# Row-tiled adapter matmuls over two PSUM banks, with a new PSUM set assignment, four-way reduction and per-half waits

A Trainium2 kernel in raw Bass, reviewed for correctness before it was run.

## The reference

~~~python
import numpy as np
import jax
import jax.numpy as jnp
def _softmax(x, axis=-1):
    return jax.nn.softmax(x, axis=axis)
def _gelu(x):
    return jax.nn.gelu(x, approximate=True)
def _silu(x):
    return jax.nn.silu(x)
def _sigmoid(x):
    return jax.nn.sigmoid(x)
def _layernorm(x, axis=-1, eps=1e-05):
    m = jnp.mean(x, axis=axis, keepdims=True)
    v = jnp.var(x, axis=axis, keepdims=True)
    return (x - m) / jnp.sqrt(v + eps)
def _scatter_add(tgt, idx, src, axis=0):
    return tgt.at[idx].add(src)
def _segment_sum(src, seg, n):
    return jax.ops.segment_sum(src, seg, n)
kernel_name = 'mk_adaln_ffn_d1_seqx_r4_86e2f0'
def setup_inputs(seed: int=0):
    np.random.seed(seed)
    _w = jnp.asarray
    def _rec_inputs():
        import jax
        import jax.numpy as jnp
        _rk = jax.random.key(seed)
        x = -7.109e-05 + 0.9999 * jax.random.normal(jax.random.fold_in(_rk, 1), (8, 256, 1024), jnp.float32)
        _lenS = 256 - jax.random.randint(jax.random.fold_in(_rk, 7), (8,), 0, max(1, 256 // 4) + 1, jnp.int32)
        _lenS2 = 256 - jax.random.randint(jax.random.fold_in(_rk, 8), (8,), 0, max(1, 256 // 4) + 1, jnp.int32)
        itok_B_0_15 = jax.random.randint(jax.random.fold_in(_rk, 11), (8,), 0, 16, jnp.int32)
        return (x, itok_B_0_15)
    x, itok_B_0_15 = _rec_inputs()
    def _L0_cond_setup():
        import jax, jax.numpy as jnp
        import numpy as np
        MAX_LORAS = 16
        IN, OUT = (1024, 1024)
        B, S = (8, 512)
        key = jax.random.key(seed)
        k1, k2, k3 = jax.random.split(key, 3)
        x = jax.random.normal(k1, (B, S, IN), dtype=jnp.float32)
        adapter_ids = jax.random.randint(k2, (B,), 0, MAX_LORAS)
        weight = jax.random.normal(k3, (MAX_LORAS, OUT, IN), dtype=jnp.float32) * 0.02
        return {'x': x, 'adapter_ids': adapter_ids, 'weight': weight}
    _L0_cond_all = _L0_cond_setup()
    _L0_cond_in = {k: v for k, v in _L0_cond_all.items() if k in ('weight',)}
    del _L0_cond_all
    def _L0_ffn_setup():
        import jax, jax.numpy as jnp
        import numpy as np
        B, L, H, Dh, M = (4, 512, 16, 64, 256)
        D = H * Dh
        key = jax.random.key(seed)
        kx, ku, kd, kp = jax.random.split(key, 4)
        x = jax.random.normal(kx, (B, L, D), dtype=jnp.float32)
        up = jax.random.normal(ku, (H, Dh, M), dtype=jnp.float32)
        down = jax.random.normal(kd, (H, M, Dh), dtype=jnp.float32)
        perm = jax.random.permutation(kp, D)
        return {'x': x, 'up': up, 'down': down, 'perm': perm}
    _L0_ffn_all = _L0_ffn_setup()
    _L0_ffn_in = {k: v for k, v in _L0_ffn_all.items() if k in ('up', 'down', 'perm')}
    del _L0_ffn_all
    return {'x': x, 'itok_B_0_15': itok_B_0_15, 'L0_cond_weight': _L0_cond_in['weight'], 'L0_ffn_up': _L0_ffn_in['up'], 'L0_ffn_down': _L0_ffn_in['down'], 'L0_ffn_perm': _L0_ffn_in['perm']}
def reference(x, itok_B_0_15, L0_cond_weight, L0_ffn_up, L0_ffn_down, L0_ffn_perm):
    import jax
    import jax.numpy as jnp
    def _L0_cond_ref(x, adapter_ids, weight):
        import jax, jax.numpy as jnp
        import numpy as np
        MAX_LORAS = 16
        IN, OUT = (1024, 1024)
        B, S = (8, 512)
        w = weight[adapter_ids]
        return jnp.einsum('bsi,boi->bso', x, w)
    def _L0_ffn_ref(x, up, down, perm):
        import jax, jax.numpy as jnp
        import numpy as np
        B, L, H, Dh, M = (4, 512, 16, 64, 256)
        D = H * Dh
        b, l, Dm = x.shape
        h, d = (up.shape[0], up.shape[1])
        unperm = jnp.argsort(perm)
        t = x.reshape(b * l, Dm)
        t = t[:, perm]
        t = t.reshape(b * l, h, d)
        t = jnp.einsum('bhd,hdm->bhm', t, up)
        t = jax.nn.gelu(t, approximate=False)
        t = jnp.einsum('bhm,hmd->bhd', t, down)
        t = t.reshape(b * l, h * d)
        t = t[:, unperm]
        out = t.reshape(b, l, Dm)
        return out
    x = x + _L0_ffn_ref(_L0_cond_ref(x, itok_B_0_15, L0_cond_weight), L0_ffn_up, L0_ffn_down, L0_ffn_perm)
    return x
_drawn_inputs = setup_inputs
def setup_inputs(seed=0):
    import zlib
    import numpy as np
    out = dict(_drawn_inputs(seed))
    spreads = {}
    factors = {}
    for name, (base, spread) in spreads.items():
        noise = np.random.default_rng([zlib.crc32(name.encode()), seed]).standard_normal(out[name].shape)
        drawn = base * np.exp(spread * noise) if base else spread * noise
        out[name] = jnp.asarray(drawn.astype(out[name].dtype))
    for name, factor in factors.items():
        out[name] = (out[name] * factor).astype(out[name].dtype)
    return out
~~~

## The kernel before

This version passed the check below.

~~~python
from contextlib import ExitStack
import numpy as np
import concourse.bass as bass
from concourse import mybir
F32 = mybir.dt.float32
F32R = mybir.dt.float32r
I32 = mybir.dt.int32
ALU = mybir.AluOpType
ACT = mybir.ActivationFunctionType
P = 128
B, S, D = 8, 256, 1024
NW = 16
H, DH, M = 16, 64, 256
KT = D // P
OU = 256
OT = OU // P
LPB = D // OU
BC = 2
CH = B // BC
TOK = BC * S
LU = BC * LPB
FU = H // 2
MT = M // P
HALF = KT // 2
NL = B * LPB
NF = CH * FU
FIRST = [(0, 1), (1, 3), (3, 5), (5, KT)]
PIECES = len(FIRST)
X_BY_ACT = 3
X_AHEAD = 3
HALF_PIECE = 2
LAST_PAIR = 1
APART = 1
WARM = 11
WRAW, WS, XS = 4, 2, 2
YS, TG, SS, HS, XR = 4, 6, 2, 4, 9
PAIR, QUAD, LEAD = 2, 4, 2
QUADS = NL // QUAD
PAIRS = NF // PAIR
BLOCKS = QUADS - LEAD - 1
TURNS = 2 * BLOCKS - 1
UP_QUAD, UP_UNITS = 2, (0, 1)
UP_HEADS = FU // len(UP_UNITS)
UP_AFTER, DOWN_AFTER = 7, 9
LATE = NF // 2
LATE_BLOCKS = {3: (0, 1), 4: (2, 3, 4, 5, 6, 7)}
SPLIT_BLOCKS = (FU - 2, FU - 1)
def build(nc, x_cols, x_rows, x_late, w, up, down, perm, ids, out_rows, out_late):
    y_rows = nc.dram_tensor("y_rows", [CH * D, TOK], F32, kind="Internal").ap()
    ctx = ExitStack()
    with ctx:
        def sb(name, shape, dt):
            return ctx.enter_context(nc.sbuf_tensor(name, shape, dt))
        def pb(name, shape):
            return ctx.enter_context(nc.psum_tensor(name, shape, F32))
        def sem(name):
            return ctx.enter_context(nc.semaphore(name))
        table = sb("table", [P, 1], F32)
        idx = sb("idx", [P, CH, FU], I32)
        idx_late = sb("idx_late", [P, 2, FU], I32)
        w_raw = sb("w_raw", [P, WRAW, KT, OU], F32)
        w_hi = sb("w_hi", [P, WS, KT, OU], F32R)
        w_lo = sb("w_lo", [P, WS, KT, OU], F32R)
        x_raw = sb("x_raw", [P, KT, S], F32)
        x_pair = sb("x_pair", [P, XS, KT, 2, S], F32R)
        x_hi, x_lo = x_pair[:, :, :, 0, :], x_pair[:, :, :, 1, :]
        up_hi = sb("up_hi", [P, FU, M], F32R)
        up_lo = sb("up_lo", [P, FU, M], F32R)
        down_sb = sb("down_sb", [P, H, MT, DH], F32)
        y_out = sb("y_out", [P, YS, OT, S], F32)
        t_raw = sb("t_raw", [P, TG, TOK], F32)
        t_hi = sb("t_hi", [P, SS, TOK], F32R)
        t_lo = sb("t_lo", [P, SS, TOK], F32R)
        hidden = sb("hidden", [P, HS, MT, 2, TOK], F32)
        rows = sb("rows", [P, XR, TOK], F32)
        ones = rows[:, 0, 0:P]
        late_rows = w_raw.rearrange("p w k o -> p (w k o)").rearrange("p (f t) -> p f t", t=2 * TOK)
        up_raw = hidden[:, 0, :, :, :].rearrange("p m h t -> p (m h t)").rearrange("p (f m) -> p f m", f=FU)
        ps = [pb(f"ps{i}", [P, 2, TOK]) for i in range(4)]
        perm_in = sem("perm_in")
        first_w_in = [[sem(f"first_w_in{g}_{n}") for n in range(PIECES)] for g in range(PAIR)]
        first_x_in = [sem(f"first_x_in{n}") for n in range(PIECES)]
        w_in = [sem(f"w_in{i}") for i in range(WRAW)]
        third_w_in = [sem(f"third_w_in{n}") for n in range(2)]
        x_in = sem("x_in")
        up_in = sem("up_in")
        down_in = sem("down_in")
        y_parked = [sem(f"y_parked{i}") for i in range(YS)]
        t_in = [sem(f"t_in{i}") for i in range(TG)]
        rows_in = [sem(f"rows_in{i}") for i in range(XR)]
        late_rows_in = [sem(f"late_rows_in{i}") for i in range(FU)]
        out_written = [sem(f"out_written{i}") for i in range(XR)]
        late_out_written = sem("late_out_written")
        ones_set = sem("ones_set")
        first_w_hi = [sem(f"first_w_hi{g}") for g in range(PAIR)]
        first_w_lo = [sem(f"first_w_lo{g}") for g in range(PAIR)]
        first_x_hi = sem("first_x_hi")
        first_x_lo = sem("first_x_lo")
        idx_ready = sem("idx_ready")
        w_hi_done = sem("w_hi_done")
        w_lo_done = sem("w_lo_done")
        x_hi_done = sem("x_hi_done")
        x_lo_done = sem("x_lo_done")
        up_hi_done = sem("up_hi_done")
        up_lo_done = sem("up_lo_done")
        first_half_done = sem("first_half_done")
        lora_done = sem("lora_done")
        y_summed = sem("y_summed")
        t_hi_done = sem("t_hi_done")
        t_lo_done = sem("t_lo_done")
        up_done = sem("up_done")
        gelu_done = sem("gelu_done")
        down_done = sem("down_done")
        added = sem("added")
        block = ctx.enter_context(nc.Block(no_gpsimd_drain=True))
        def late_half(f):
            return slice(f // FU % 2 * TOK, (f // FU % 2 + 1) * TOK)
        def row_place(f):
            return late_rows[:, f % FU, late_half(f)] if f >= LATE else rows[:, f % XR, :]
        def lora_of(q):
            return range(QUAD * q, QUAD * (q + 1)) if q < QUADS else range(0)
        def block_behind(q):
            return q - LEAD if 0 <= q - LEAD < BLOCKS else None
        def up_set(f):
            p = f // PAIR
            if p < TURNS:
                return ((p + 1) // 2 + 1 - p % 2 + f) % 2
            return (p - TURNS + BLOCKS + f) % 2
        def units(p):
            return range(PAIR * p, PAIR * (p + 1)) if 0 <= p < PAIRS else range(0)
        def up_banks(f, m):
            return ps[2 * up_set(f) + m]
        def down_bank(f):
            p = f // PAIR
            if p < TURNS - 1:
                return ps[2 * ((p // 2 + 1) % 2) + p % 2][:, f % 2, :]
            return ps[2 * ((p + 1 - TURNS + BLOCKS) % 2)][:, f % 2, :]
        def y_bank(g, o):
            q = g // QUAD
            return ps[2 * ((q + g % QUAD // 2 + (q == LEAD)) % 2) + g % 2][:, o, :].rearrange("p (c s) -> p c s", c=2)
        def token_parts(f):
            return (slice(0, S), slice(S, TOK)) if f == NF - 1 else (slice(0, TOK),)
        def down_place(f, n):
            if n == 1:
                return ps[LAST_PAIR][:, 0, 0:S]
            return down_bank(f)[:, token_parts(f)[0]]
        def w_landed(g):
            return 16 * (g // WRAW + (g % WRAW > PAIR))
        @block.sync
        def _(sp):
            def adapter_of(b):
                return sp.value_load(ids[0:1, b:b + 1], min_val=0, max_val=NW - 1)
            def w_rows(adapter, i, k):
                return w[bass.ds(adapter * LPB + i, 1), :, k, :].rearrange("a p k o -> (a p) k o")
            def load_third_w(adapter):
                for n in range(2):
                    k = slice(n * HALF, (n + 1) * HALF)
                    sp.dma_start(w_raw[:, PAIR, k, :], w_rows(adapter, PAIR, k)).then_inc(third_w_in[n], 16)
            def load_w(g, adapter):
                if WRAW <= g < WRAW + PAIR:
                    sp.wait_ge(first_w_lo[g - WRAW], PIECES)
                elif g >= WRAW + PAIR:
                    sp.wait_ge(w_lo_done, 2 * (g - WRAW - PAIR + 1))
                sp.dma_start(w_raw[:, g % WRAW, :, :], w_rows(adapter, g % LPB, slice(0, KT))).then_inc(w_in[g % WRAW], 16)
            def load_x(b):
                if b == 1:
                    sp.wait_ge(first_x_lo, PIECES)
                else:
                    sp.wait_ge(x_lo_done, b - 1)
                sp.dma_start(x_raw[:, :, :], x_cols[b, :, 0:KT, :]).then_inc(x_in, 16)
            adapter = adapter_of(0)
            def load_first_w(g, n):
                k = slice(*FIRST[n])
                sp.dma_start(w_raw[:, g, k, :], w_rows(adapter, g, k)).then_inc(first_w_in[g][n], 16)
            for n in range(PIECES):
                load_first_w(0, n)
                if n + 1 >= X_BY_ACT and n + 1 < PIECES:
                    k = slice(*FIRST[n + 1])
                    sp.dma_start(x_raw[:, k, :], x_cols[0, :, k, :]).then_inc(first_x_in[n + 1], 16)
                load_first_w(1, n)
            load_third_w(adapter)
            for g in range(PAIR + 1, NL):
                if g % LPB == 0:
                    adapter = adapter_of(g // LPB)
                load_w(g, adapter)
                if g % LPB == 3 and g // LPB + 1 < B:
                    load_x(g // LPB + 1)
                if g == UP_AFTER:
                    sp.dma_start(up_raw[:, :, :], up).then_inc(up_in, 16)
                if g == DOWN_AFTER:
                    sp.dma_start(down_sb[:, :, :, :], down).then_inc(down_in, 16)
        @block.gpsimd
        def _(pool):
            pool.dma_start(idx[:, 0, :], perm).then_inc(perm_in, 16)
            pool.wait_ge(perm_in, 16)
            for chunk in range(1, CH):
                nc.gpsimd.tensor_scalar(idx[:, chunk, :], idx[:, 0, :], D * chunk, None, ALU.add).then_inc(idx_ready, 1)
            for half in range(2):
                nc.gpsimd.tensor_scalar(idx_late[:, half, :], idx[:, 0, :], 2, half, ALU.mult, ALU.add).then_inc(idx_ready, 1)
            pool.wait_ge(idx_ready, CH - 1 + 2)
            def rows_of(f):
                return bass.IndirectOffsetOnAxis(ap=idx[:, f // FU, f % FU:f % FU + 1], axis=0)
            def gather_t(f):
                chunk = f // FU
                if f % FU == 0:
                    for s in range(YS):
                        pool.wait_ge(y_parked[s], 16 * (LU // YS) * (chunk + 1))
                if f >= TG:
                    pool.wait_ge(t_lo_done, f - TG + 1)
                nc.gpsimd.indirect_dma_start(t_raw[:, f % TG, :], None, y_rows[0:D * (chunk + 1), :],
                                             rows_of(f)).then_inc(t_in[f % TG], 16)
            def gather_rows(f):
                if f >= XR:
                    pool.wait_ge(out_written[f % XR], 16 * (f // XR))
                nc.gpsimd.indirect_dma_start(row_place(f), None, x_rows, rows_of(f)).then_inc(rows_in[f % XR], 16)
            def block_rows(b):
                return bass.IndirectOffsetOnAxis(ap=idx[:, 0, b:b + 1], axis=0)
            def gather_late_rows(b):
                g = NL - WRAW + b // 2
                pool.wait_ge(w_lo_done, 2 * (g - PAIR + 1))
                nc.gpsimd.indirect_dma_start(late_rows[:, b, :], None, x_late, block_rows(b)).then_inc(late_rows_in[b], 16)
            def scatter(f):
                pool.wait_ge(added, f + 1)
                nc.gpsimd.indirect_dma_start(out_rows, rows_of(f), row_place(f), None).then_inc(out_written[f % XR], 16)
            def scatter_late(f):
                if f % FU in SPLIT_BLOCKS or f >= NF - FU:
                    pool.wait_ge(added, f + 1)
                if f % FU in SPLIT_BLOCKS:
                    half = bass.IndirectOffsetOnAxis(ap=idx_late[:, f // FU % 2, f % FU:f % FU + 1], axis=0)
                    nc.gpsimd.indirect_dma_start(out_late.rearrange("d (h t) -> (d h) t", h=2), half, row_place(f),
                                                 None).then_inc(late_out_written, 16)
                elif f >= NF - FU:
                    nc.gpsimd.indirect_dma_start(out_late, block_rows(f % FU), late_rows[:, f % FU, :],
                                                 None).then_inc(late_out_written, 16)
            def gather_t_pair(p):
                for f in units(p):
                    if f < NF:
                        gather_t(f)
            def scatter_pair(p):
                for f in units(p):
                    if f < LATE:
                        scatter(f)
                    else:
                        scatter_late(f)
            gather_t_pair(0)
            for f in range(3):
                gather_rows(f)
            gather_t_pair(1)
            gather_t_pair(2)
            for k in range(BLOCKS):
                if k > 0:
                    gather_t_pair(2 * k + 2)
                    scatter_pair(2 * k - 2)
                gather_t_pair(2 * k + 3)
                if k > 0:
                    scatter_pair(2 * k - 1)
                pool.wait_ge(lora_done, OT * (QUAD * (k + LEAD + 1) + 1))
                for f in range(4 * k + 3, 4 * k + 7):
                    if f < LATE:
                        gather_rows(f)
                for b in LATE_BLOCKS.get(k, ()):
                    gather_late_rows(b)
            for p in range(2 * BLOCKS + 2, PAIRS + 4):
                gather_t_pair(p)
                scatter_pair(p - 4)
            for s in range(XR):
                pool.wait_ge(out_written[s], 16 * ((LATE - 1 - s) // XR + 1))
            pool.wait_ge(late_out_written, 16 * (FU + len(SPLIT_BLOCKS)))
        @block.scalar
        def _(act):
            def third_w_high(n):
                act.wait_ge(third_w_in[n], 16)
                if n == 0:
                    act.wait_ge(first_half_done, 1)
                else:
                    act.wait_ge(lora_done, OT)
                k = slice(n * HALF, (n + 1) * HALF)
                nc.scalar.activation(w_hi[:, PAIR % WS, k, :], w_raw[:, PAIR, k, :], ACT.Copy).then_inc(w_hi_done, 1)
            def w_high(g):
                act.wait_ge(w_in[g % WRAW], w_landed(g))
                act.wait_ge(lora_done, OT * (g - WS + 1))
                for n in range(2):
                    k = slice(n * HALF, (n + 1) * HALF)
                    nc.scalar.activation(w_hi[:, g % WS, k, :], w_raw[:, g % WRAW, k, :], ACT.Copy).then_inc(w_hi_done, 1)
            def x_high(b):
                act.wait_ge(x_in, 16 * b)
                if b >= XS:
                    act.wait_ge(lora_done, OT * LPB * (b - XS + 1))
                nc.scalar.activation(x_hi[:, b % XS, :, :], x_raw[:, :, :], ACT.Copy).then_inc(x_hi_done, 1)
            def up_high(n):
                f = slice(n * UP_HEADS, (n + 1) * UP_HEADS)
                act.wait_ge(up_in, 16)
                nc.scalar.activation(up_hi[:, f, :], up_raw[:, f, :], ACT.Copy).then_inc(up_hi_done, 1)
            def y_park(g):
                row = (g // LU) * D + (g % LPB) * OU
                tok = (g // LPB % BC) * S
                act.wait_ge(y_summed, OT * (g + 1))
                act.dma_start(y_rows[row:row + OU, tok:tok + S].rearrange("(o p) s -> p o s", o=OT),
                              y_out[:, g % YS, :, :]).then_inc(y_parked[g % YS], 16)
            def t_high(f):
                act.wait_ge(t_in[f % TG], 16 * (f // TG + 1))
                if f >= SS:
                    act.wait_ge(up_done, MT * (f - SS + 1))
                nc.scalar.activation(t_hi[:, f % SS, :], t_raw[:, f % TG, :], ACT.Copy).then_inc(t_hi_done, 1)
            def gelu(f):
                if f == 0:
                    act.wait_ge(up_lo_done, len(UP_UNITS))
                if f >= HS:
                    act.wait_ge(down_done, f - HS + 1)
                for m in range(MT):
                    act.wait_ge(up_done, MT * f + m + 1)
                    nc.scalar.activation(hidden[:, f % HS, m, :, :], up_banks(f, m)[:, :, :], ACT.Gelu).then_inc(gelu_done, 1)
            for n in range(X_BY_ACT):
                k = slice(*FIRST[n])
                act.dma_start(x_raw[:, k, :], x_cols[0, :, k, :]).then_inc(first_x_in[n], 16)
            def first_x_high(n):
                k = slice(*FIRST[n])
                act.wait_ge(first_x_in[n], 16)
                nc.scalar.activation(x_hi[:, 0, k, :], x_raw[:, k, :], ACT.Copy).then_inc(first_x_hi, 1)
            def first_w_high(g, n):
                k = slice(*FIRST[n])
                act.wait_ge(first_w_in[g][n], 16)
                nc.scalar.activation(w_hi[:, g, k, :], w_raw[:, g, k, :], ACT.Copy).then_inc(first_w_hi[g], 1)
            act.wait_ge(ones_set, 1)
            nc.scalar.activation(table[:, :], ones[:, 0:1], ACT.Gelu)
            for n in range(X_AHEAD):
                first_x_high(n)
            for n in range(PIECES):
                if n >= X_AHEAD:
                    first_x_high(n)
                for g in range(PAIR):
                    first_w_high(g, n)
            for n in range(2):
                third_w_high(n)
            w_high(PAIR + 1)
            for q in range(QUADS):
                k = block_behind(q)
                for g in lora_of(q):
                    if q > LEAD and g % QUAD == 0:
                        for f in units(2 * (q - LEAD) - 1):
                            t_high(f)
                    if g % QUAD == (0 if q > LEAD else 2) and q + 1 < B:
                        x_high(q + 1)
                    if q == LEAD and g % QUAD == 2:
                        for f in units(0):
                            t_high(f)
                    if g % QUAD < 3 and PAIR <= g < NL - 2:
                        w_high(g + 2)
                    if q != LEAD or g % QUAD < 3:
                        y_park(g)
                    if q == UP_QUAD and g % QUAD in UP_UNITS:
                        up_high(UP_UNITS.index(g % QUAD))
                if k:
                    for f in units(2 * k - 1):
                        gelu(f)
                        t_high(f + PAIR)
                if k == 0:
                    gelu(0)
                    y_park(QUAD * q + 3)
                if QUAD * q + 5 < NL:
                    w_high(QUAD * q + 5)
                if k is not None:
                    for f in units(2 * k):
                        if f > 0:
                            gelu(f)
            for p in range(TURNS, PAIRS):
                for f in units(p):
                    gelu(f)
                    if p + 1 < PAIRS:
                        t_high(f + PAIR)
        @block.vector
        def _(dve):
            def w_low_half(g, n):
                k = slice(n * HALF, (n + 1) * HALF)
                dve.wait_ge(w_hi_done, 2 * (g - PAIR) + n + 1)
                nc.vector.tensor_tensor(w_lo[:, g % WS, k, :], w_raw[:, g % WRAW, k, :],
                                        w_hi[:, g % WS, k, :].bitcast(F32), ALU.subtract).then_inc(w_lo_done, 1)
            def w_low(g):
                for n in range(2):
                    w_low_half(g, n)
            def x_low(b):
                dve.wait_ge(x_hi_done, b)
                nc.vector.tensor_tensor(x_lo[:, b % XS, :, :], x_raw[:, :, :], x_hi[:, b % XS, :, :].bitcast(F32),
                                        ALU.subtract).then_inc(x_lo_done, 1)
            def up_low(n):
                f = slice(n * UP_HEADS, (n + 1) * UP_HEADS)
                dve.wait_ge(up_hi_done, n + 1)
                nc.vector.tensor_tensor(up_lo[:, f, :], up_raw[:, f, :], up_hi[:, f, :].bitcast(F32),
                                        ALU.subtract).then_inc(up_lo_done, 1)
            def t_low(f):
                dve.wait_ge(t_hi_done, f + 1)
                nc.vector.tensor_tensor(t_lo[:, f % SS, :], t_raw[:, f % TG, :], t_hi[:, f % SS, :].bitcast(F32),
                                        ALU.subtract).then_inc(t_lo_done, 1)
            def y_sum(g):
                if g >= YS:
                    dve.wait_ge(y_parked[g % YS], 16 * (g // YS))
                for o in range(OT):
                    dve.wait_ge(lora_done, OT * g + o + 1)
                    nc.vector.tensor_reduce(y_out[:, g % YS, o, :], y_bank(g, o).rearrange("p c s -> p s c"),
                                            mybir.AxisListType.X, ALU.add).then_inc(y_summed, 1)
            def add_x(f):
                if f >= LATE:
                    dve.wait_ge(late_rows_in[f % FU], 16)
                else:
                    dve.wait_ge(rows_in[f % XR], 16 * (f // XR + 1))
                for n, tok in enumerate(token_parts(f)):
                    dve.wait_ge(down_done, f + n + 1)
                    last = nc.vector.tensor_tensor(row_place(f)[:, tok], down_place(f, n), row_place(f)[:, tok], ALU.add)
                last.then_inc(added, 1)
            def first_x_low(n):
                k = slice(*FIRST[n])
                dve.wait_ge(first_x_hi, n + 1)
                nc.vector.tensor_tensor(x_lo[:, 0, k, :], x_raw[:, k, :], x_hi[:, 0, k, :].bitcast(F32),
                                        ALU.subtract).then_inc(first_x_lo, 1)
            def first_w_low(g, n):
                k = slice(*FIRST[n])
                dve.wait_ge(first_w_hi[g], n + 1)
                nc.vector.tensor_tensor(w_lo[:, g, k, :], w_raw[:, g, k, :], w_hi[:, g, k, :].bitcast(F32),
                                        ALU.subtract).then_inc(first_w_lo[g], 1)
            nc.vector.memset(ones, 1.0).then_inc(ones_set, 1)
            for n in range(X_AHEAD):
                first_x_low(n)
            for n in range(PIECES):
                if n >= X_AHEAD:
                    first_x_low(n)
                for g in range(PAIR):
                    first_w_low(g, n)
            w_low(PAIR)
            for q in range(QUADS):
                k = block_behind(q)
                for g in lora_of(q):
                    if q > LEAD and g % QUAD == 0:
                        for f in units(2 * (q - LEAD) - 1):
                            t_low(f)
                    if g % QUAD == (0 if q > LEAD else 2) and q + 1 < B:
                        x_low(q + 1)
                    if q == LEAD and g % QUAD >= 2:
                        n = g % QUAD - 2
                        y_sum(g)
                        if n == 0:
                            for f in units(0):
                                t_low(f)
                        w_low_half(QUAD * (q + 1), n)
                    else:
                        y_sum(g)
                        if g % QUAD < 3 and 0 < g < NL - 2:
                            w_low(g + 2)
                    if q == UP_QUAD and g % QUAD in UP_UNITS:
                        up_low(UP_UNITS.index(g % QUAD))
                if k:
                    for i in range(PAIR):
                        t_low(PAIR * 2 * k + i)
                        add_x(PAIR * (2 * k - 2) + i)
                    for f in units(2 * k - 1):
                        add_x(f)
                if QUAD * q + 5 < NL:
                    w_low(QUAD * q + 5)
            for p in range(TURNS, PAIRS):
                if p + 1 < PAIRS:
                    for f in units(p + 1):
                        t_low(f)
                for f in units(p - 1):
                    add_x(f)
            for f in units(PAIRS - 1):
                add_x(f)
        @block.tensor
        def _(pe):
            def warm():
                pe.wait_ge(ones_set, 1)
                for n in range(WARM):
                    nc.tensor.matmul(ps[3][:, 1, 0:P], ones, ones, start=True, stop=True)
            def first_lora_piece(g, n):
                ks = range(*FIRST[n])
                pe.wait_ge(first_x_lo, n + 1)
                pe.wait_ge(first_w_hi[g], n + 1)
                for o in range(OT):
                    col = slice(o * P, (o + 1) * P)
                    for k in ks:
                        nc.tensor.matmul(y_bank(g, o), w_hi[:, g, k, col], x_pair[:, 0, k, :, :], start=(k == 0), stop=False)
                pe.wait_ge(first_w_lo[g], n + 1)
                for o in range(OT):
                    col = slice(o * P, (o + 1) * P)
                    for k in ks:
                        last = nc.tensor.matmul(y_bank(g, o)[:, 0, :], w_lo[:, g, k, col], x_hi[:, 0, k, :], start=False, stop=(k == KT - 1))
                    if n == PIECES - 1:
                        last.then_inc(lora_done, 1)
                if g == 0 and n == HALF_PIECE:
                    last.then_inc(first_half_done, 1)
            def lora_unit(g):
                b, ws = g // LPB, g % WS
                xs = b % XS
                if g % LPB == 0:
                    pe.wait_ge(x_lo_done, b)
                q = g // QUAD
                if q > LEAD:
                    f = PAIR * 2 * (q - LEAD - 1) + g % QUAD // 2
                    pe.wait_ge(gelu_done, MT * f + g % 2 + 1)
                elif q == LEAD:
                    pe.wait_ge(y_summed, OT * (g - QUAD + 1))
                elif q > 0:
                    pe.wait_ge(y_summed, OT * (g - 1 if g % QUAD < 2 else g - 5))
                for o in range(OT):
                    col = slice(o * P, (o + 1) * P)
                    acc = y_bank(g, o)
                    for n in range(2):
                        ks = range(n * HALF, (n + 1) * HALF)
                        if o == 0:
                            pe.wait_ge(w_hi_done, 2 * (g - PAIR) + n + 1)
                        for k in ks:
                            nc.tensor.matmul(acc, w_hi[:, ws, k, col], x_pair[:, xs, k, :, :], start=(k == 0), stop=False)
                        if o == 0:
                            pe.wait_ge(w_lo_done, 2 * (g - PAIR) + n + 1)
                        for k in ks:
                            last = nc.tensor.matmul(acc[:, 0, :], w_lo[:, ws, k, col], x_hi[:, xs, k, :], start=False, stop=(k == KT - 1))
                    last.then_inc(lora_done, 1)
            def up_unit(f):
                p, ts = f // PAIR, f % SS
                behind_quad = p == 0 or p % 2 == 1 and p <= TURNS
                q = (p + 1) // 2 + LEAD
                if f == 0:
                    pe.wait_ge(up_lo_done, len(UP_UNITS))
                if behind_quad:
                    pe.wait_ge(y_summed, OT * (QUAD * q + 2 * (f % 2 + 1)))
                elif f % 2 == 1:
                    pe.wait_ge(added, f - 1 if p < TURNS else f - 3)
                pe.wait_ge(t_lo_done, f + 1)
                for m in range(MT):
                    col = slice(m * P, (m + 1) * P)
                    if not behind_quad and f % 2 == 0:
                        pe.wait_ge(gelu_done, MT * (f - 1) + m + 1)
                    if not behind_quad and f % 2 == 1 and p > TURNS:
                        pe.wait_ge(gelu_done, MT * (f - 3) + m + 1)
                    acc = up_banks(f, m)
                    for h in range(2):
                        own = slice(h * DH, (h + 1) * DH)
                        nc.tensor.matmul(acc[:, h, :], up_hi[own, f % FU, col], t_hi[own, ts, :], start=True, stop=False)
                    for h in range(2):
                        own = slice(h * DH, (h + 1) * DH)
                        nc.tensor.matmul(acc[:, h, :], up_hi[own, f % FU, col], t_lo[own, ts, :], start=False, stop=False)
                    for h in range(2):
                        own = slice(h * DH, (h + 1) * DH)
                        last = nc.tensor.matmul(acc[:, h, :], up_lo[own, f % FU, col], t_hi[own, ts, :], start=False, stop=True)
                    last.then_inc(up_done, 1)
            def down_unit(f):
                if f == 0:
                    pe.wait_ge(down_in, 16)
                p = f // PAIR
                if f % PAIR == 0:
                    if p < TURNS - 1:
                        pe.wait_ge(gelu_done, MT * PAIR * (p // 2 * 2 + 1) + p % 2 + 1)
                    else:
                        pe.wait_ge(gelu_done, MT * PAIR * (p + 1) + 1 if p + 1 < PAIRS else MT * NF)
                for n, tok in enumerate(token_parts(f)):
                    acc = down_place(f, n)
                    for m in range(MT):
                        pe.wait_ge(gelu_done, MT * f + m + 1)
                        for h in range(2):
                            last = nc.tensor.matmul(acc[h * DH:(h + 1) * DH, :], down_sb[:, 2 * (f % FU) + h, m, :],
                                                    hidden[:, f % HS, m, h, tok], start=(m == 0), stop=(m == MT - 1))
                    last.then_inc(down_done, 1)
            warm()
            for n in range(PIECES):
                for g in range(PAIR):
                    first_lora_piece(g, n)
            for q in range(QUADS):
                k = block_behind(q)
                for g in lora_of(q):
                    if g >= PAIR:
                        lora_unit(g)
                if k:
                    for f in units(2 * k - 1):
                        up_unit(f)
                    for f in units(2 * k - 2):
                        down_unit(f)
                    for f in units(2 * k - 1):
                        down_unit(f)
                if k is not None:
                    for f in units(2 * k):
                        up_unit(f)
            for p in range(TURNS, PAIRS):
                for f in units(p):
                    up_unit(f)
                for f in units(p - 1):
                    down_unit(f)
            for f in units(PAIRS - 1):
                down_unit(f)
def kernel(x, itok_B_0_15, L0_cond_weight, L0_ffn_up, L0_ffn_down, L0_ffn_perm):
    import concourse.bacc as bacc
    from concourse.bass_utils import run_bass_kernel_spmd
    x, w = np.asarray(x), np.asarray(L0_cond_weight)
    up, down = np.asarray(L0_ffn_up), np.asarray(L0_ffn_down)
    perm, ids = np.asarray(L0_ffn_perm), np.asarray(itok_B_0_15)
    def apart(slices):
        return np.pad(slices, ((0, 0), (0, 0), (0, APART), (0, 0)))
    arrays = {
        "x_cols": apart(x.reshape(B, S, KT, P).transpose(0, 3, 2, 1)),
        "x_rows": x.reshape(CH, BC, S, D)[:CH // 2].transpose(0, 3, 1, 2).reshape(CH // 2 * D, TOK),
        "x_late": x.reshape(CH, BC, S, D)[CH // 2:].transpose(3, 0, 1, 2).reshape(D, 2 * TOK),
        "w": apart(w.reshape(NW * LPB, OU, KT, P).transpose(0, 3, 2, 1)),
        "up": up.reshape(FU, 2, DH, M).transpose(1, 2, 0, 3).reshape(P, FU, M),
        "down": down.reshape(H, MT, P, DH).transpose(2, 0, 1, 3),
        "perm": perm.reshape(FU, P).T,
        "ids": ids.reshape(1, B),
    }
    arrays = {n: np.ascontiguousarray(a) for n, a in arrays.items()}
    nc = bacc.Bacc("TRN2", target_bir_lowering=False, num_devices=1)
    aps = [nc.dram_tensor(n, a.shape, mybir.dt.from_np(a.dtype), kind="ExternalInput").ap() for n, a in arrays.items()]
    out_rows = nc.dram_tensor("out_rows", [CH // 2 * D, TOK], F32, kind="ExternalOutput").ap()
    out_late = nc.dram_tensor("out_late", [D, 2 * TOK], F32, kind="ExternalOutput").ap()
    build(nc, *aps, out_rows, out_late)
    got = run_bass_kernel_spmd(nc, [arrays], core_ids=[0]).results[0]
    rows = got["out_rows"].reshape(CH // 2, D, BC, S).transpose(0, 2, 3, 1)
    late = got["out_late"].reshape(D, CH // 2, BC, S).transpose(1, 2, 3, 0)
    return np.ascontiguousarray(np.concatenate([rows, late])).reshape(B, S, D)
~~~

## The change

From unit 2 on, each 128-row contraction of the adapter matmul is split into two 64-row halves. The halves sit in different row groups of the PE array and accumulate into the two banks of one `ps` tensor, so they can run side by side. A unit now takes a whole PSUM set, one `ps` tensor per 128-column output half. `y_sum` adds the four partial sums, two row halves by two x terms, in one `tensor_reduce` over `XY`. Waits become finer: each output half waits only for the reader of the `ps` tensor it is about to overwrite.

~~~diff
--- before.py
+++ after.py
@@ -21,8 +21,9 @@
 LU = BC * LPB
 FU = H // 2
 MT = M // P
 HALF = KT // 2
+ROWS = P // 2
 NL = B * LPB
 NF = CH * FU
 FIRST = [(0, 1), (1, 3), (3, 5), (5, KT)]
 PIECES = len(FIRST)
@@ -134,11 +135,15 @@
             p = f // PAIR
             if p < TURNS - 1:
                 return ps[2 * ((p // 2 + 1) % 2) + p % 2][:, f % 2, :]
             return ps[2 * ((p + 1 - TURNS + BLOCKS) % 2)][:, f % 2, :]
-        def y_bank(g, o):
+        def y_set(g):
             q = g // QUAD
-            return ps[2 * ((q + g % QUAD // 2 + (q == LEAD)) % 2) + g % 2][:, o, :].rearrange("p (c s) -> p c s", c=2)
+            return (max(q, LEAD) + g + (q <= LEAD)) % 2
+        def first_bank(g, o):
+            return ps[2 * y_set(g) + 1][:, o, :].rearrange("p (c s) -> p c s", c=2)
+        def y_tiles(g, o):
+            return ps[2 * y_set(g) + o].rearrange("p r (c s) -> p r c s", c=2)
         def token_parts(f):
             return (slice(0, S), slice(S, TOK)) if f == NF - 1 else (slice(0, TOK),)
         def down_place(f, n):
             if n == 1:
@@ -395,10 +400,14 @@
                 if g >= YS:
                     dve.wait_ge(y_parked[g % YS], 16 * (g // YS))
                 for o in range(OT):
                     dve.wait_ge(lora_done, OT * g + o + 1)
-                    nc.vector.tensor_reduce(y_out[:, g % YS, o, :], y_bank(g, o).rearrange("p c s -> p s c"),
-                                            mybir.AxisListType.X, ALU.add).then_inc(y_summed, 1)
+                    if g < PAIR:
+                        nc.vector.tensor_reduce(y_out[:, g % YS, o, :], first_bank(g, o).rearrange("p c s -> p s c"),
+                                                mybir.AxisListType.X, ALU.add).then_inc(y_summed, 1)
+                    else:
+                        nc.vector.tensor_reduce(y_out[:, g % YS, o, :], y_tiles(g, o).rearrange("p r c s -> p s r c"),
+                                                mybir.AxisListType.XY, ALU.add).then_inc(y_summed, 1)
             def add_x(f):
                 if f >= LATE:
                     dve.wait_ge(late_rows_in[f % FU], 16)
                 else:
@@ -475,14 +484,14 @@
                 pe.wait_ge(first_w_hi[g], n + 1)
                 for o in range(OT):
                     col = slice(o * P, (o + 1) * P)
                     for k in ks:
-                        nc.tensor.matmul(y_bank(g, o), w_hi[:, g, k, col], x_pair[:, 0, k, :, :], start=(k == 0), stop=False)
+                        nc.tensor.matmul(first_bank(g, o), w_hi[:, g, k, col], x_pair[:, 0, k, :, :], start=(k == 0), stop=False)
                 pe.wait_ge(first_w_lo[g], n + 1)
                 for o in range(OT):
                     col = slice(o * P, (o + 1) * P)
                     for k in ks:
-                        last = nc.tensor.matmul(y_bank(g, o)[:, 0, :], w_lo[:, g, k, col], x_hi[:, 0, k, :], start=False, stop=(k == KT - 1))
+                        last = nc.tensor.matmul(first_bank(g, o)[:, 0, :], w_lo[:, g, k, col], x_hi[:, 0, k, :], start=False, stop=(k == KT - 1))
                     if n == PIECES - 1:
                         last.then_inc(lora_done, 1)
                 if g == 0 and n == HALF_PIECE:
                     last.then_inc(first_half_done, 1)
@@ -491,42 +500,48 @@
                 xs = b % XS
                 if g % LPB == 0:
                     pe.wait_ge(x_lo_done, b)
                 q = g // QUAD
-                if q > LEAD:
-                    f = PAIR * 2 * (q - LEAD - 1) + g % QUAD // 2
-                    pe.wait_ge(gelu_done, MT * f + g % 2 + 1)
-                elif q == LEAD:
-                    pe.wait_ge(y_summed, OT * (g - QUAD + 1))
-                elif q > 0:
-                    pe.wait_ge(y_summed, OT * (g - 1 if g % QUAD < 2 else g - 5))
                 for o in range(OT):
                     col = slice(o * P, (o + 1) * P)
-                    acc = y_bank(g, o)
+                    acc = y_tiles(g, o)
+                    if g < QUAD:
+                        if o == 1:
+                            pe.wait_ge(y_summed, OT * (g - PAIR + 1))
+                    elif q > LEAD and g % QUAD < PAIR:
+                        pe.wait_ge(gelu_done, MT * (PAIR * 2 * (q - LEAD - 1) + g % QUAD) + o + 1)
+                    else:
+                        pe.wait_ge(y_summed, OT * (g - PAIR) + o + 1)
                     for n in range(2):
                         ks = range(n * HALF, (n + 1) * HALF)
                         if o == 0:
                             pe.wait_ge(w_hi_done, 2 * (g - PAIR) + n + 1)
                         for k in ks:
-                            nc.tensor.matmul(acc, w_hi[:, ws, k, col], x_pair[:, xs, k, :, :], start=(k == 0), stop=False)
+                            for r in range(2):
+                                own = slice(r * ROWS, (r + 1) * ROWS)
+                                nc.tensor.matmul(acc[:, r, :, :], w_hi[own, ws, k, col], x_pair[own, xs, k, :, :],
+                                                 start=(k == 0), stop=False)
                         if o == 0:
                             pe.wait_ge(w_lo_done, 2 * (g - PAIR) + n + 1)
                         for k in ks:
-                            last = nc.tensor.matmul(acc[:, 0, :], w_lo[:, ws, k, col], x_hi[:, xs, k, :], start=False, stop=(k == KT - 1))
+                            for r in range(2):
+                                own = slice(r * ROWS, (r + 1) * ROWS)
+                                last = nc.tensor.matmul(acc[:, r, 0, :], w_lo[own, ws, k, col], x_hi[own, xs, k, :],
+                                                        start=False, stop=(k == KT - 1))
                     last.then_inc(lora_done, 1)
             def up_unit(f):
                 p, ts = f // PAIR, f % SS
                 behind_quad = p == 0 or p % 2 == 1 and p <= TURNS
                 q = (p + 1) // 2 + LEAD
                 if f == 0:
                     pe.wait_ge(up_lo_done, len(UP_UNITS))
-                if behind_quad:
-                    pe.wait_ge(y_summed, OT * (QUAD * q + 2 * (f % 2 + 1)))
-                elif f % 2 == 1:
+                if not behind_quad and f % 2 == 1:
                     pe.wait_ge(added, f - 1 if p < TURNS else f - 3)
                 pe.wait_ge(t_lo_done, f + 1)
                 for m in range(MT):
                     col = slice(m * P, (m + 1) * P)
+                    if behind_quad:
+                        pe.wait_ge(y_summed, OT * (QUAD * q + PAIR + f % 2) + m + 1)
                     if not behind_quad and f % 2 == 0:
                         pe.wait_ge(gelu_done, MT * (f - 1) + m + 1)
                     if not behind_quad and f % 2 == 1 and p > TURNS:
                         pe.wait_ge(gelu_done, MT * (f - 3) + m + 1)
~~~

## The check

The check is the build for the chip, then a run in the instruction-level simulator with its race detector on. The run must end, and the outputs must be finite and agree with the reference within bounds. The ways it can end:

A. it passes
B. a data race: two accesses to the same memory (SBUF, PSUM or DRAM) that nothing orders, a PSUM bank conflict among them
C. a semaphore race: a wait that different increments can meet, or an increment or clear that is not ordered with a wait and can change what the wait sees
D. deadlock or hang: instructions wait on each other for ever, whether the build finds the cycle, the simulator stops, or the run times out
E. NaN or inf turns up in an output or on the way
F. wrong values: finite, but they differ from the reference by more than the check allows
G. a read of memory that was never written or still holds another tile's data, or an access out of bounds
H. the build refuses the kernel: no space, an operand or instruction that the hardware rules do not allow, or a check of the builder such as low-precision accumulation
I. the chip stops the program with an error

## The review, before the run

**PSUM ownership (highest risk).** `y_set(g)` gives (g+1)%2 for g ≤ 11, and (q+g)%2 after that. Units 12 to 15 use sets 1,0,1,0, units 16 to 19 use 0,1,0,1, and units 28 to 31 use 1,0,1,0.

Users of set 1 in PE order:
- unit 0 (`ps[3]` only), then units 2, 4, 6, 8, 10, then up 0
- units 12, 14, up 2, down pairs 0 and 1, up 5
- units 17, 19, up 7, up 8
- units 20, 22, up 10, down pairs 4 and 5, up 13
- units 25, 27, up 15, up 16
- units 28, 30, up 18, then up and down units only

Set 0 has the complementary list.

Each handover, with numbers:
- **Units 2 and 3.** At `o == 0` they touch `ps[2]` and `ps[0]`, which nothing has used. At `o == 1` they wait for `y_summed` 2 and 4, which means both halves of units 0 and 1 have been read from `ps[3]` and `ps[1]`.
- **Units 4 to 11, and the second half of later quads.** `OT * (g - PAIR) + o + 1` is the reduction of half o of unit g-2. That unit has the same set and the same `ps` tensor.
- **First two units of quads 3 to 7.** The `gelu_done` wait resolves to gelu f = 0/1, 4/5, 8/9, 12/13, 16/17 at m = o. `up_set` of those f is 1/0, 0/1, 1/0, 0/1, 1/0, which matches `y_set` of units 12/13, 16/17, 20/21, 24/25, 28/29.
- **Up units behind a quad.** `OT * (QUAD * q + PAIR + f % 2) + m + 1` names units 10/11, 14/15, 18/19, 22/23, 26/27, 30/31. Their sets equal `up_set` for f = 0/1, 2/3, 6/7, 10/11, 14/15, 18/19.
- **Down banks and remaining up units.** Their waits are unchanged. Pair 0 still waits for gelu 2 m 0, and up 5 for `added` 4. Their predecessors in the banks are the same up and down units as before.

**Warm-up.** `ps[3][:, 1, 0:P]` is now overwritten first by unit 0 rather than unit 3. Both writers are on PE in program order, and the later group opens with `start=(k == 0)`.

**Banks within a unit.** Row tile r writes only bank r (`acc[:, r, :, :]`), and one bank holds exactly its 512 fp32 columns. The PSUM page of the Trainium skill warns about two row tiles in one bank at once, and about a second start clearing a group's bits; neither happens here. While DVE reads `ps[2s]`, PE writes `ps[2s+1]` or the other set.

**Completion.** `last` is the r = 1 matmul at k = 7. The TensorE page states that matmuls complete in program order, so r = 0 is covered. `up_unit` already relies on this.

**Deadlock.** The new `y_summed` waits could close a cycle with DVE order. For units 3 to 31 except the first two of quads 3 to 7, the wait on `y_sum(g-2)` adds nothing new, because DVE issues `w_low(g)` after `y_sum(g-2)` and the unit already needs `w_lo_done`. Unit 2 waits for `y_sum(0)`, which needs only the first pieces and `w_low(2)`. Unit 13 needs gelu 1, which ACT runs after `w_high(13)`; of PE's counts that call waits only for `lora_done` 24. The up units wait for reductions that precede every dependent `add_x`.

**Semaphore counts.** `lora_done` and `y_summed` still rise by two per unit, each from one engine in order. All their other consumers (`third_w_high`, `w_high`, `x_high`, `y_park`, `y_sum`, the pool waits) keep their meaning.

**Operands.** 64-row F32R operands starting at partitions 0 and 64, with 128 output columns, already appear in `up_unit`. The 3-D output and moving patterns existed before with 128 rows.

**Reduction.** `p s r c` has shape [128, 256, 2, 2]. Reducing `XY` removes r and c and leaves [128, 256], the shape of `y_out[:, g % YS, o, :]`. Units 0 and 1 keep `first_bank` for both writing and reading.

**Numerics.** Every k and both row halves are summed once, and hi·hi, hi·lo and lo·hi are all present. The second x half never gets `stop=True`, as before.

**Least trust.** The `XY` reduction deserves the least trust. It is the only new instruction form, it spans two banks, and r and c could be merged into one dimension of stride 256. A builder that merged dimensions before counting axes would refuse it or reduce wrongly. The shapes as written are consistent, and GELU already reads two banks in one instruction.

Chances: A 88%, B 4%, C 1%, D 2%, E 0.5%, F 1.5%, G 0.5%, H 2%, I 0.5%.

Forecast: A

## The result

The version passed the check. It also gave the right result on a Trainium2 chip.

## Which parts matter

Each of these was run through the same check:

- the change without its part at lines 510 to 514 (from `nc.tensor.matmul(acc, w_hi[:, ws, k, col], x_pair[:, xs, k, :, :], sta`) of the kernel before: was refused by the build ("AssertionError: matmul output free dimension mismatch: expected 512 (rhs free dimension), but got 1024 /   line 619, in kernel: build(nc, *aps, out_rows, out_late) /   line 475, in build: @block.tensor")

## Why

The change holds because three things move together: which PSUM set a unit owns, which earlier reader its wait names, and how the partial sums are combined.

**Set assignment.** `y_set` returns `(max(q, LEAD) + g + (q <= LEAD)) % 2`. For units 0 to 11 that is (g+1)%2, so units g and g-2 share a set across quad boundaries. From quad 3 it is (q+g)%2. Units 12/13 get sets 1/0, the sets `up_set` gives f = 0/1. Units 14/15 keep 1/0, which `up_set` gives f = 2/3.

Dropping the term `(q <= LEAD)` would put unit 10 in set 0 and unit 11 in set 1. Up 0 writes set 1 but would still wait only for the sums of unit 10, so it could overwrite unit 11's sums before DVE read them (not run).

**Handover from sums to sums.** `pe.wait_ge(y_summed, OT * (g - PAIR) + o + 1)` names half o of unit g-2. That half was read from `ps[2 * y_set(g) + o]`, the tensor about to be overwritten.

**Handover from GELU to sums.** The first two units of quads 3 to 7 wait on `gelu_done` instead. Unit 12 waits for 1 and then 2, which are gelu 0 at m = 0 and m = 1. The general wait would name `y_sum(10)`, which was already finished before up 0 wrote the set. ACT's read of that set would then be unordered with PE's write (not run).

**First units.** Units 0 and 1 still pack both output halves into one `ps` tensor. `first_bank` places them in `ps[3]` and `ps[1]`. Units 2 and 3 therefore open in the unused `ps[2]` and `ps[0]`, and at `o == 1` they wait for `y_summed` 2 and 4. Without the `+ 1` in `first_bank`, unit 2 could write `ps[2]` at `o == 0`, where this branch has no wait, while unit 0's sums were still there (not run).

**Up units behind a quad.** The new value `OT * (QUAD * q + PAIR + f % 2) + m + 1` gives 21 and 22 for f = 0. DVE issues `y_sum(10)` before `t_low(0)`, and up 0 already waits for `t_lo_done` ahead of the new wait, so the wait of up 0 adds no cycle.

**Row halves.** `own` selects the same 64 partitions in the weights and in x, and half r writes only `acc[:, r, ...]`, one bank of 512 fp32 columns. Each bank opens with its own `start=(k == 0)`. The PSUM page of the Trainium skill states that a starting matmul clears the written-bits of the whole bank in the quadrants it writes. If both halves shared a bank, each with its own start, the first half's opening product would be lost: overwritten by the second start on the same columns, or by the first half's next matmul on other columns (not run).

**Reduction.** `"p r c s -> p s r c"` with `XY` sums two row halves and two x terms into [128, 256]. Reducing only `X` would have left a row-half axis.

**What the evidence settles.** The full version passed with the race detector on and gave the right result on a chip. The one left-out part, the two split matmuls, was refused: "matmul output free dimension mismatch: expected 512 (rhs free dimension), but got 1024". This confirms that `y_tiles` spans two banks and needs the r index. No run removed a wait or altered `y_set`, so the necessity of each wait rests on reading. No timing is shown.

## On a chip

This version did give the right result on a Trainium2 chip. The PSUM page of the Trainium skill says row tiles writing one bank and quadrant at once raise a collision error or, at very few columns, give silently wrong sums. By the code each half stays in its own bank, so that case does not arise; whether the two halves actually ran side by side, and what that gained, is not shown.

## The review in hindsight

The forecast of A was right. The deciding step was listing the users of set 1 in PE order and matching each wait to the last reader of the same `ps` tensor, with `y_set` and `up_set` compared unit by unit for both the first and the last pair of a quad.

The doubt about the `XY` reduction was fairly placed, since it was the one new instruction form, and the passing run closed it.

The deadlock argument for the up units was short: "The up units wait for reductions that precede every dependent `add_x`." It did not mention that on DVE `w_low_half(12, 0)` stands between `y_sum(10)` and `y_sum(11)`, and up 1 waits for the latter. The counts close it: `w_high(12)` on ACT needs `lora_done` 22, which units 0 to 10 supply, and the old code already made up 1 wait for `y_summed` 24. The conclusion stands.

## What to carry to other kernels

When a change reassigns PSUM banks, list the users of each bank in issue order and check that every wait names the last reader of that very bank, above all where ownership passes between kinds of work. When a contraction is split over row groups, give each half its own bank, because row tiles that write one bank and quadrant at once collide on the chip and a starting matmul clears the written-bits of the whole bank in the quadrants it writes, and make the reduction sum over the added axis. For each wait made stricter, see whether the waiting engine already waits, at that point or earlier, for something the producer issues later; where that existing wait comes after the new one, check that the producer needs nothing the waiting engine issues between the two.
